# A change to a kernel

A Trainium2 kernel in raw Bass. Each change is traced through the code before it is run; then its result is given, and at the end why.

## The inputs

From the reference program:

~~~python
kernel_name = 'mk_macaron_d1_jaxref_r8_33ad34'
_drawn_inputs = setup_inputs
def setup_inputs(seed: int=0):
    np.random.seed(seed)
    _w = jnp.asarray
    def _L0_attn_setup():
        import jax, jax.numpy as jnp
        import numpy as np
        D_MODEL = 256
        NUM_HEADS = 16
        HEAD_DIM = D_MODEL // NUM_HEADS
        SCALE = HEAD_DIM ** (-0.5)
        ALPHA = 1.0
        key = jax.random.key(seed)
        ks = jax.random.split(key, 9)
        B, T = (2, 256)
        s = 0.02
        w = lambda k: jax.random.normal(k, (D_MODEL, D_MODEL), jnp.float32) * s
        b = lambda k: jax.random.normal(k, (D_MODEL,), jnp.float32) * s
        return {'x': jax.random.normal(ks[0], (B, T, D_MODEL), jnp.float32), 'q_w': w(ks[1]), 'q_b': b(ks[2]), 'k_w': w(ks[3]), 'k_b': b(ks[4]), 'v_w': w(ks[5]), 'v_b': b(ks[6]), 'o_w': w(ks[7]), 'o_b': b(ks[8])}
    _L0_attn_in = _L0_attn_setup()
    def _L0_ffn_setup():
        import jax, jax.numpy as jnp
        import numpy as np
        TOPK = 2
        NORM_TOPK = True
        SCALE = 1.0
        EPS = 1e-09
        key = jax.random.key(seed)
        ks = jax.random.split(key, 9)
        h, i, E = (256, 128, 16)
        std = 0.02
        return {'x': jax.random.normal(ks[0], (1, 256, h), jnp.float32), 'Wr': jax.random.normal(ks[1], (E, h), jnp.float32) * std, 'bias': jnp.zeros((E,), jnp.float32), 'Wg': jax.random.normal(ks[2], (E, h, i), jnp.float32) * std, 'Wu': jax.random.normal(ks[3], (E, h, i), jnp.float32) * std, 'Wd': jax.random.normal(ks[4], (E, i, h), jnp.float32) * std, 'sWg': jax.random.normal(ks[5], (h, i), jnp.float32) * std, 'sWu': jax.random.normal(ks[6], (h, i), jnp.float32) * std, 'sWd': jax.random.normal(ks[7], (i, h), jnp.float32) * std}
    _L0_ffn_in = _L0_ffn_setup()
    _d = {'L0_attn_x': _L0_attn_in['x'], 'L0_attn_q_w': _L0_attn_in['q_w'], 'L0_attn_q_b': _L0_attn_in['q_b'], 'L0_attn_k_w': _L0_attn_in['k_w'], 'L0_attn_k_b': _L0_attn_in['k_b'], 'L0_attn_v_w': _L0_attn_in['v_w'], 'L0_attn_v_b': _L0_attn_in['v_b'], 'L0_attn_o_w': _L0_attn_in['o_w'], 'L0_attn_o_b': _L0_attn_in['o_b'], 'L0_ffn_Wr': _L0_ffn_in['Wr'], 'L0_ffn_bias': _L0_ffn_in['bias'], 'L0_ffn_Wg': _L0_ffn_in['Wg'], 'L0_ffn_Wu': _L0_ffn_in['Wu'], 'L0_ffn_Wd': _L0_ffn_in['Wd'], 'L0_ffn_sWg': _L0_ffn_in['sWg'], 'L0_ffn_sWu': _L0_ffn_in['sWu'], 'L0_ffn_sWd': _L0_ffn_in['sWd']}
    _x0 = _d['L0_attn_x']
    _d['L0_attn_x'] = jax.random.normal(jax.random.fold_in(jax.random.key(seed), 1), (2, 512, 256), dtype=_x0.dtype)
    del _x0
    return _d
def setup_inputs(seed=0):
    import zlib
    import numpy as np
    out = dict(_drawn_inputs(seed))
    spreads = {'L0_ffn_bias': (0.0, 0.8)}
    factors = {'L0_attn_q_w': 8.0,
     'L0_attn_q_b': 64.0,
     'L0_attn_k_w': 8.0,
     'L0_attn_k_b': 22.548,
     'L0_attn_v_b': 8.0,
     'L0_attn_o_b': 2.954,
     'L0_ffn_Wr': 7.39,
     'L0_ffn_Wg': 6.784,
     'L0_ffn_Wu': 6.694,
     'L0_ffn_Wd': 6.69,
     'L0_ffn_sWg': 4.845,
     'L0_ffn_sWu': 4.753,
     'L0_ffn_sWd': 4.769}
    for name, (base, spread) in spreads.items():
        noise = np.random.default_rng([zlib.crc32(name.encode()), seed]).standard_normal(out[name].shape)
        drawn = base * np.exp(spread * noise) if base else spread * noise
        out[name] = jnp.asarray(drawn.astype(out[name].dtype))
    for name, factor in factors.items():
        out[name] = (out[name] * factor).astype(out[name].dtype)
    return out
~~~

## The kernel

This version passes the check below. Parts that the changes do not touch are left out, as marked.

~~~python
from contextlib import ExitStack
import concourse.bass as bass
from concourse import mybir
ALU = mybir.AluOpType
ACT = mybir.ActivationFunctionType
AX = mybir.AxisListType
F32 = mybir.dt.float32
F32R = mybir.dt.float32r
BF16 = mybir.dt.bfloat16
F16 = mybir.dt.float16
I32 = mybir.dt.int32
# ... lines 12 to 18 stand in the diff
    N = B * SEQ
    NT = N // P
    KT = D // P
    NP_ = NT // 2
    H, HD = 16, 16
    QT = SEQ // P
    NB = (2 * N + E * (P - 1)) // P
    G = 4
    NG = B * H // G
    RING = 4
# ... lines 29 to 32 left out
    XW = D + 1
    NOWHERE = 1 << 29
    STK = 6 * HD
    STM = STK + 2
    STD = STM + 3
    VW = HD + 1
    assert (P, KT, F, NB, QT) == (128, 2, 128, 31, 4)
# ... lines 40 to 46 stand in the diff
        def sb(name, shape, dt=F32, to=ctx):
            return to.enter_context(nc.sbuf_tensor(name, shape, dt))
        def sem(name):
            return ctx.enter_context(nc.semaphore(name))
        bank = [ctx.enter_context(nc.psum_tensor(f"bank{i}", [P, 512], F32)) for i in range(8)]
        wh = sb("wh", [P, E + 1, WE], F32R)
        r0 = ExitStack()
        w_raw = sb("w_raw", [P, E + 1, WE], F32, r0)
        r0.close()
        wl = sb("wl", [P, E + 1, WE], F32R)
        rw = [sb(f"rw_{i}", [P, KT, E], F32R) for i in "hl"]
        rw_s = sb("rw_s", [P, KT, E])
        res = sb("res", [P, NT, D])
# ... lines 60 to 66 left out
        stats = sb("stats", [P, NT, 6])
        mv = sb("mv", [P, NT, 2])
        rstd = sb("rstd", [P, NT])
# ... lines 70 to 78 stand in the diff
        rb = sb("rb", [P, E])
        dn = sb("dn", [P, E])
        kk = sb("kk", [P, NT])
# ... lines 82 to 87 left out
        gate = sb("gate", [P, 2, NT])
        nblk = sb("nblk", [P, E])
        base = sb("base", [P, E])
# ... lines 91 to 94 left out
        r1 = ExitStack()
        xnT = [sb(f"xnT_{i}", [P, KT, N], F32R, r1) for i in "hl"]
        r1.close()
        r1 = ExitStack()
        sb("below_wa", [P, 2 * KT * N], F32, r1)
        r0 = ExitStack()
        wa_raw = [sb(f"wa_raw{j}", [P, KT, D], F32, r0) for j in "qkv"]
        r0.close()
        wa_l = [sb(f"wa{j}_l", [P, KT, D], F32R, r1) for j in "qkv"]
        wa = [[sb(f"wa{j}_h", [P, KT, D], F32R, r1), wa_l[j]] for j in range(3)]
# ... lines 105 to 110 stand in the diff
        xT = [[sb(f"xT{j}_{i}", [P, KT, P], F32R, r2) for i in "hl"] for j in range(2)]
        sg = [sb(f"sg{i}", [P, F], F32, r2) for i in range(2)]
        hm = [sb(f"hm{i}", [P, F], F32, r2) for i in range(2)]
        hT = [[sb(f"hT{j}_{i}", [P, P], F32R, r2) for i in "hl"] for j in range(2)]
        ysb = [sb(f"ysb{i}", [P, D], F32, r2) for i in range(RING)]
        zeros = sb("zeros", [P, XW], F32, r2)
        lgT = sb("lgT", [E, N], F32, r2)
        lg = sb("lg", [P, NT, E], F32, r2)
        pr = sb("pr", [P, NT, E], F32, r2)
        tmp = sb("tmp", [P, NT, E], F32, r2)
        oh = sb("oh", [P, 2, NT, E], F32, r2)
# ... lines 122 to 128 stand in the diff
        r3 = ExitStack()
        pq = [sb(f"pq{i}", [P, 512], F32, r3) for i in range(2)]
        part = [sb(f"part{j}", [P, 3, SEQ], BF16, r3) for j in range(3)]
        for t in (0, NT // 2):
            part.append(xn[:, t:t + 4, :].rearrange("p t d -> p (t d)")[:, 0:3 * SEQ // 2].bitcast(BF16)
                        .rearrange("p (i t) -> p i t", i=3))
        r3.close()
        r3 = ExitStack()
        junk = [sb(f"junk{i}", [P, 512], BF16, r3) for i in range(3)]
        negm = [sb(f"negm{i}", [P, 2, G * QT], BF16, r3) for i in range(2)]
        mmax = [sb(f"mmax{i}", [P, G * QT], F32, r3) for i in range(2)]
        mT = [sb(f"mT{i}", [2 * G * QT, P], BF16, r3) for i in range(2)]
        rc = sb("rc", [P, QT, G], F32, r3)
        osb = [sb(f"osb{i}", [P, 512], F32, r3) for i in range(2)]
        wo_h = sb("wo_h", [P, KT, D], F32R, r3)
        r0 = ExitStack()
        wo_raw = sb("wo_raw", [P, KT, D], F32, r0)
        r0.close()
        wo = [wo_h, sb("wo_l", [P, KT, D], F32R, r3)]
        r3.close()
        sb("below_v", [P, 3584], F32)
        V = sb("V", [P, NT, H * VW + 16])
        s_x = [sem(f"s_x{r}") for r in range(NP_)]
        s_small = sem("s_small")
        s_const = sem("s_const")
# ... lines 154 to 157 left out
        s_rw = sem("s_rw")
# ... lines 159 to 161 left out
        s_pool = sem("s_pool")
# ... lines 163 to 189 left out
        s_ysh = sem("s_ysh")
        s_ye = sem("s_ye")
# ... lines 192 to 203 stand in the diff
        s_qk = sem("s_qk")
        s_ph = sem("s_ph")
        s_pr = sem("s_pr")
        s_pm = sem("s_pm")
# ... lines 208 to 225 left out
        s_wo = sem("s_wo")
        s_o = sem("s_o")
# ... lines 228 to 234 stand in the diff
        off = [512, 1024, 896]
        LEAD = 6
# ... lines 237 to 239 left out
        def three(eng, to, xs, ws, ins):
            terms = [(k, a, b) for k in range(KT) for a, b in ((0, 0), (0, 1), (1, 0))] if ins is None else ins
            for i, (k, a, b) in enumerate(terms):
                mm = eng.matmul(to, xs(k, a), ws(k, b), start=i == 0, stop=i == len(terms) - 1)
# ... lines 244 to 251 left out
        def _(sp):
            def load_x(r):
                sp.dma_start(res[:, 2 * r:2 * r + 2, :], x_v[:, 2 * r:2 * r + 2, :]).then_inc(s_x[r], 16)
            def load_expert(q):
                sp.dma_start(w_raw[:, order[q], :], experts[order[q]]).then_inc(s_w[q], 16)
            for r in range(NP_):
                load_x(r)
            sp.dma_start(rw_s[:], r_w).then_inc(s_small, 16)
            sp.dma_start(rb[:], r_b.partition_broadcast(P)).then_inc(s_small, 16)
# ... lines 261 to 268 stand in the diff
                load_expert(q)
            sp.wait_ge(s_zero, 3)
            sp.dma_start(slots_x.rearrange("(p a) d -> p a d", p=P),
                         zeros[:, None, :].to_broadcast([P, NB, XW])).then_inc(s_fill, 16)
            for q in range(6, E + 1):
                load_expert(q)
            def blocks(f):
                def load(q, r):
                    sp.dma_start(xb[r][:], slots_x[bass.ds((q * RING + r) * P, P), :]).then_inc(s_xb[r], 16)
                def step(q, r):
                    sp.wait_ge(s_xt, q * RING + (r + f * NB + 1))
                    sp.wait_ge(s_yi, q * RING + (r + f * NB + 1))
                    load(q + 1, r)
                for i in range(4):
                    sp.wait_ge(s_sc[i], 16 * NT // 2 * (f + 1))
                for b in range(RING):
                    load(0, b)
                with sp.Fori(0, NB // RING - 1) as n:
# ... lines 287 to 290 left out
            def load_results(f):
                for r in range(RING):
                    sp.wait_ge(s_ys[r], 16 * ((NB - r + RING - 1) // RING) * (f + 1))
                rows_v = results.rearrange("(f k t p) d -> f t p k d", f=2, k=2, p=P)
                for t in range(NT):
                    if t >= 4:
                        sp.wait_ge(s_cmb, NT * f + t - 3)
                    sp.dma_start(yg[t % 4][:], rows_v[f, t]).then_inc(s_yg[t % 4], 16)
            def attention():
                def store_parts(it):
                    sp.wait_ge(s_pl, it + 1)
                    c, m, op = it // 4, it // 2 % 2, it % 2
                    sp.dma_start(parts_d[op, m, c].rearrange("i p t -> p i t"), part[it % 5][:])\
                        .then_inc(s_pd[it], 16)
                def load_stacks(g):
                    c, hg = g // 4, g % 4
                    for it in (4 * c + hg // 2 * 2, 4 * c + hg // 2 * 2 + 1):
                        sp.wait_ge(s_pd[it], 16)
                    if g >= 3:
                        sp.wait_ge(s_st, 3 * G * (g - 2))
                    for op, stk in ((1, stk_k), (0, stk_q)):
                        row = 0
                        for a, n in ((0, 3), (1, 2), (2, 1)):
                            src = parts_d[op, hg // 2, c].rearrange("i (d h) t -> d i h t", d=HD)
                            src = src[:, :, hg % 2 * G:(hg % 2 + 1) * G, :].rearrange("d i h t -> d i (h t)")
                            src = src[:, a:a + 1, :].to_broadcast([HD, n, G * SEQ]) if op else src[:, 0:n, :]
                            dst = stk[g % 3][row:row + n * HD, :, :].rearrange("p h t -> p (h t)")
# ... lines 318 to 326 stand in the diff
                    sp.dma_start(dst, mT[g % 2][:]).then_inc(s_mr[g % 2], 16)
                for it in (0, 1):
                    store_parts(it)
                load_stacks(0)
# ... lines 331 to 337 stand in the diff
                    store_parts(it)
                load_stacks(2)
# ... lines 340 to 350 left out
            for t in range(NT):
                sp.wait_ge(s_cmb, NT + t + 1)
                sp.dma_start(out_v[:, t, :], res[:, t, :]).then_inc(s_out, 16)
            sp.wait_ge(s_out, 16 * NT)
        @block.gpsimd
        def _(pool):
            steps = [0]
            def link(ins):
                steps[0] += 1
                ins.then_inc(s_pool, 1)
                pool.wait_ge(s_pool, steps[0])
            pool.memset(eps[:], EPS_LN).then_inc(s_zero, 1)
            pool.memset(zeros[:, 0:D], 0.0).then_inc(s_zero, 1)
            pool.memset(zeros[:, D:XW].bitcast(I32), NOWHERE).then_inc(s_zero, 1)
            link(pool.memset(ident[:], 0.0))
            pool.affine_select(out=ident[:], in_=ident[:], compare_op=ALU.not_equal, fill=1.0, base=0,
                               pattern=[[-1, P]], channel_multiplier=1).then_inc(s_const, 1)
# ... lines 368 to 374 left out
            link(pool.affine_select(out=lt[:], in_=lt[:], compare_op=ALU.is_gt, fill=0.0, base=0,
                                    pattern=[[1, E], [-1, E]], channel_multiplier=0))
            link(pool.memset(ones_b[:], 1.0))
            link(pool.affine_select(out=below_b[:], in_=ones_b[:], compare_op=ALU.is_gt, fill=0.0, base=0,
                                    pattern=[[1, P]], channel_multiplier=-1))
            pool.tensor_copy(ident_b[:], ident[:]).then_inc(s_const, 1)
# ... lines 381 to 386 left out
            def scatter(f):
                for k in range(2):
                    for half in range(2):
# ... lines 390 to 392 left out
                        elif half == 0:
                            pool.wait_ge(s_xn, NP_ * (2 * f + 1))
# ... lines 395 to 400 left out
                        for t in tiles:
                            where = bass.IndirectOffsetOnAxis(ap=slot[:, k, t:t + 1], axis=0)
                            pool.indirect_dma_start(slots_x, where, xn[:, t, :], None)\
                                .then_inc(s_sc[2 * k + half], 16)
            def scatter_results(f):
                def step(b, live):
# ... lines 407 to 409 left out
                    if live[3]:
                        c = b - 3
                        pool.wait_ge(s_ye, f * NB + c + 1)
                        pool.wait_ge(s_yi, f * NB + c + 1)
                        where = bass.IndirectOffsetOnAxis(ap=yi[c % (2 * RING)][:], axis=0)
# ... lines 415 to 448 stand in the diff
            scatter_results(0)
            for it in range(8):
                if it == 3:
                    pool.wait_ge(s_xn, 2 * NP_)
                    pool.wait_ge(s_pl, it)
                    for i in range(3):
                        pool.memset(stk_q[i][STK:STM + 1, :, :], 1.0).then_inc(s_ones, 1)
                    pool.wait_ge(s_ones, 3)
                pool.wait_ge(s_pm, it + 1)
                pool.tensor_tensor(part[it % 5][:, 2, :], pq[it % 2][:], part[it % 5][:, 1, :], ALU.subtract)\
                    .then_inc(s_pl, 1)
            for t in range(NT):
                pool.tensor_tensor(res[:, t, :], res[:, t, :], ob[:], ALU.add).then_inc(s_resb, 1)
            for it in range(3, 8):
                pool.wait_ge(s_pd[it], 16)
            raw = wo_raw[:]
            pool.dma_start(raw, o_w).then_inc(s_wos, 16)
            pool.wait_ge(s_wos, 16)
            link(pool.tensor_copy(wo[0][:], raw))
            pool.tensor_tensor(wo[1][:], raw, wo[0][:].bitcast(F32), ALU.subtract).then_inc(s_wo, 1)
# ... lines 469 to 471 left out
        def _(act):
            def load_table(func):
                act.activation(warm[:], eps[:], func)
            def split_high(q):
                act.wait_ge(s_w[q], 16)
                act.activation(wh[:, order[q], :], w_raw[:, order[q], :], ACT.Copy).then_inc(s_whi, 1)
            def deviation(n, r):
                act.wait_ge(s_mv, NP_ * n + r + 1)
                act.activation(dev[:, 2 * r:2 * r + 2], mv[:, 2 * r:2 * r + 2, 1], ACT.Sqrt, bias=eps[:])\
                    .then_inc(s_dev, 1)
            def turn_high(n, r):
                act.wait_ge(s_tr, NP_ * n + r + 1)
                src = bank[r % 2][:].rearrange("p (k t) -> p k t", k=KT)
                act.activation(xnT[0][:, :, 2 * P * r:2 * P * (r + 1)], src, ACT.Copy).then_inc(s_thi, 1)
            def norm_turns(n, turn):
# ... lines 487 to 494 stand in the diff
                    act.wait_ge(s_hm, j - 1)
                act.activation(sg[par][:], bank[2 + par][:, 0:F], ACT.Silu).then_inc(s_sg, 1)
            def hidden_high(j, par, first):
# ... lines 498 to 500 left out
                act.activation(hT[par][0][:], bank[4 + par][:, 0:P], ACT.Copy).then_inc(s_hth, 1)
            def ffn(f):
                load_table(ACT.Exp)
                for i in range(2):
                    act.wait_ge(s_rt, 2 * f + i + 1)
                    act.activation(lgT[:, i * 512:(i + 1) * 512], bank[2 + i][0:E, :], ACT.Copy).then_inc(s_lt, 1)
                act.wait_ge(s_lg, f + 1)
# ... lines 508 to 520 stand in the diff
                        act.wait_ge(s_xt, f * NB + b + 1)
                        if b < 2:
                            act.wait_ge(s_gu, j - 1)
                        act.activation(xT[b % 2][0][:], bank[b % 2][:, 0:D].rearrange("p (k t) -> p k t", k=KT),
                                       ACT.Copy).then_inc(s_xth, 1)
# ... lines 526 to 528 left out
                        hidden_high(j - 2, j % 2, False)
                over_blocks(step)
# ... lines 531 to 540 stand in the diff
                act.wait_ge(s_qk, it + 1)
                if it >= 5:
                    act.wait_ge(s_pd[it - 5], 16)
                act.activation(part[it % 5][:, 0, :], bank[2 + it % 2][:], ACT.Identity, bias=qkb[:, op, m:m + 1])\
                    .then_inc(s_ph, 1)
            load_table(ACT.Sqrt)
            act.wait_ge(s_qkb, 1)
            for r in range(3):
# ... lines 549 to 562 stand in the diff
                if g >= 2:
                    act.wait_ge(s_otr, g - 1)
                if g == 0:
# ... lines 566 to 577 stand in the diff
            out_of_v(NG - 1)
            for r in range(NP_):
# ... lines 580 to 584 left out
        def _(pe):
            def turn(n, r):
                if r >= 2:
                    pe.wait_ge(s_tlo, NP_ * n + r - 1)
# ... lines 589 to 593 left out
            def rows(t):
# ... lines 595 to 608 left out
            def ffn(f, n):
                for r in range(NP_):
                    pe.wait_ge(s_tlo, NP_ * n + r + 1)
# ... lines 612 to 647 left out
                if f == 0:
                    pe.wait_ge(s_wlo_v, len(VEC_LOWS))
                    pe.wait_ge(s_wlo_p, len(POOL_LOWS))
                whl = [w[:].rearrange("p e n -> p (e n)") for w in (wh, wl)]
                at = {}
                def step(b, live):
# ... lines 654 to 673 left out
                    if live[3]:
                        if f or b >= 5:
                            pe.wait_ge(s_ye, n - 4)
                        down(j - 3, (j - 3) % 2, lambda c: whl[c][:, bass.ds(at[b - 3] + KT * GU, D)])
                over_blocks(step)
            pe.wait_ge(s_const, 1)
            for r in range(NP_):
                pe.wait_ge(s_xn, r + 1)
                turn(0, r)
            pe.wait_ge(s_rw, 2)
            pe.wait_ge(s_const, 2)
            ffn(0, 0)
            def v_products(c):
                for t in range(c * QT, (c + 1) * QT):
                    if t >= 2:
                        pe.wait_ge(s_v, t - 1)
                    three(pe, bank[4 + t % 2][:, 0:D], rows(t), lambda k, b: wa[2][b][:, k, :], None)\
                        .then_inc(s_vp, 1)
            def qk_product(it):
                c, m, op = it // 4, it // 2 % 2, it % 2
                if it >= 2:
                    pe.wait_ge(s_pr, it - 1)
                three(pe, bank[2 + it % 2][:], lambda k, a: wa[op][a][:, k, m * P:(m + 1) * P],
                      lambda k, b: xnT[b][:, k, c * SEQ:(c + 1) * SEQ], None).then_inc(s_qk, 1)
            for c in range(B):
                for r in (2 * c, 2 * c + 1):
# ... lines 700 to 706 stand in the diff
                for it in range(4 * c, 4 * c + 4):
                    qk_product(it)
            v_products(1)
            def score(n, i):
                g, u, num = n // G, n % G, QT * n + QT - 1 - i
                if n % G == 0 and i == QT - 1:
# ... lines 713 to 715 left out
                pe.matmul(bank[s_bank[num % 3]][:, 0:(i + 1) * P], stk_k[g % 3][0:STK, u, i * P:(i + 1) * P],
                          stk_q[g % 3][0:STK, u, 0:(i + 1) * P], start=True, stop=True).then_inc(s_s, 1)
            def scores_t(n, i):
# ... lines 719 to 723 left out
                q, k = stk_q[g % 3], stk_k[g % 3]
                if i == 0:
                    pe.matmul(bank[2][:], ident_b[:], dec_d[:, None, :].to_broadcast([P, QT, P]), start=True,
                              stop=False, skip_group_check=True)
                    for j in range(QT):
                        tile = slice(j * P, (j + 1) * P)
                        mm = pe.matmul(bank[2][:, tile], q[0:STM, u, tile], k[0:STM, u, tile], start=False,
# ... lines 731 to 737 left out
            def maxima_turn(g):
# ... lines 739 to 741 left out
                pe.transpose(bank[7][:].bitcast(BF16)[0:2 * G * QT, 0:P], negm[g % 2][:].rearrange("p a n -> p (a n)"),
                             ident_b[:]).then_inc(s_mt, 1)
            def times_v(g, j):
# ... lines 745 to 749 left out
                for behind_it in (False, True)[0:1 + (j < QT - 1)]:
                    lo, hi, at = ((j + 1) * P, SEQ, off[j]) if behind_it else (j * P, (j + 1) * P, j * P)
                    for u in range(G):
                        n, h = G * g + u, G * hg + u
                        mm = pe.matmul(bank[6][32 * u:32 * u + 32, lo:hi], V[:, c * QT + j, h * VW:h * VW + 32],
                                       ct[n % 6][:, at:at + hi - lo], start=j == 0, stop=not behind_it,
                                       skip_group_check=True)
                if j == QT - 1:
                    mm.then_inc(s_pv, 1)
            def out_turn(g):
# ... lines 760 to 763 left out
                for i in range(QT):
                    mm = pe.transpose(bank[7][:, i * P:(i + 1) * P], osb[g % 2][:, i * P:(i + 1) * P], ident[:])
# ... lines 766 to 772 stand in the diff
                    pe.wait_ge(s_ones, 3)
                    pe.wait_ge(s_dec, 96)
                for i in range(QT):
                    if 0 <= ahead < NH:
                        score(ahead, QT - 1 - i)
# ... lines 778 to 785 left out
            for r in range(NP_):
                pe.wait_ge(s_att, 4 * (r // 2 + 1))
                turn(2, r)
            pe.wait_ge(s_tlo, 3 * NP_)
            pe.wait_ge(s_wo, 1)
            for t in range(NT):
                if t >= 2:
                    pe.wait_ge(s_res2, t - 1)
                three(pe, bank[2 + t % 2][:, 0:D], rows(t), lambda k, b: wo[b][:, k, :], None).then_inc(s_o, 1)
            for r in range(NP_):
                pe.wait_ge(s_xn, 2 * NP_ + r + 1)
# ... lines 797 to 799 left out
        def _(dve):
            steps = [0]
            def link(ins):
                steps[0] += 1
                ins.then_inc(s_dv, 1)
                dve.wait_ge(s_dv, steps[0])
            def split_low(i):
# ... lines 807 to 809 left out
                dve.tensor_tensor(wl[:, e, :], w_raw[:, e, :], wh[:, e, :].bitcast(F32), ALU.subtract)\
                    .then_inc(s_wlo_v, 1)
            def statistics(r):
                for t in (2 * r, 2 * r + 1):
                    ins = dve.bn_stats(stats[:, t, :], res[:, t, :])
# ... lines 815 to 818 left out
            def normal_rows(n, r):
                dve.wait_ge(s_dev, NP_ * n + r + 1)
                link(dve.reciprocal(rstd[:, 2 * r:2 * r + 2], dev[:, 2 * r:2 * r + 2]))
                for t in (2 * r, 2 * r + 1):
                    ins = dve.tensor_scalar(xn[:, t, 0:D], res[:, t, :], mv[:, t, 0:1], rstd[:, t:t + 1],
                                            ALU.subtract, ALU.mult)
                ins.then_inc(s_xn, 1)
            def turn_low(n, r):
                dve.wait_ge(s_thi, NP_ * n + r + 1)
# ... lines 828 to 840 stand in the diff
                return a.unsqueeze(2).to_broadcast([P, NT, E])
            def over_t(a):
                return a[:, None, :].to_broadcast([P, NT, E])
# ... lines 844 to 850 stand in the diff
                link(red(mx[:], lg[:], AX.X, ALU.max))
                tt(lg[:], lg[:], over_e(mx[:]), ALU.subtract).then_inc(s_lg, 1)
                dve.wait_ge(s_ex, f + 1)
                link(red(mx[:], pr[:], AX.X, ALU.add))
                link(dve.reciprocal(rsum[:], mx[:]))
                link(tt(pr[:], pr[:], over_e(rsum[:]), ALU.mult))
                for k in range(2):
                    src = pr
                    if k:
                        link(dve.scalar_tensor_tensor(out=lg[:].rearrange("p t e -> p (t e)"),
                                                      in0=oh[:, 0].rearrange("p t e -> p (t e)"), scalar=-4.0,
                                                      in1=pr[:].rearrange("p t e -> p (t e)"), op0=ALU.mult,
                                                      op1=ALU.add))
# ... lines 864 to 866 left out
                    link(tt(tmp[:], tmp[:], over_t(dn[:]), ALU.mult))
                    link(red(fst[:], tmp[:], AX.X, ALU.max))
                    link(tt(oh[:, k], over_t(dn[:]), over_e(fst[:]), ALU.is_equal))
                tt(ohs[:], oh[:, 0], oh[:, 1], ALU.add).then_inc(s_oh, 1)
                link(tt(fst[:], top[:, 0, :], top[:, 1, :], ALU.add))
                link(dve.tensor_scalar(fst[:], fst[:], EPS_TOP, None, ALU.add))
# ... lines 873 to 896 left out
                dve.tensor_scalar(bexi[:, 0:NB], bex[:], float(WE), None, ALU.mult).then_inc(s_slot, 1)
            def hidden(j, par):
                dve.wait_ge(s_sg, j + 1)
            def times_up(j, par, first):
# ... lines 901 to 903 left out
                dve.tensor_tensor(hm[par][:], sg[par][:], bank[2 + par][:, F:GU], ALU.mult).then_inc(s_hm, 1)
            def hidden_low(j, par):
                dve.wait_ge(s_hth, j + 1)
                dve.tensor_tensor(hT[par][1][:], bank[4 + par][:, 0:P], hT[par][0][:].bitcast(F32), ALU.subtract)\
                    .then_inc(s_htl, 1)
            def ffn(f):
                route(f)
                for i in range(NT + 3):
# ... lines 912 to 916 left out
                    if 0 <= i - 3 < NT:
                        dve.wait_ge(s_y, j - 2)
                        dve.scalar_tensor_tensor(out=res[:, i - 3, :], in0=bank[6 + (j - 3) % 2][:, 0:D], scalar=0.5,
# ... lines 920 to 925 stand in the diff
                        dve.wait_ge(s_xth, f * NB + b + 1)
                        dve.tensor_tensor(xT[b % 2][1][:], bank[b % 2][:, 0:D].rearrange("p (k t) -> p k t", k=KT),
                                          xT[b % 2][0][:].bitcast(F32), ALU.subtract).then_inc(s_xtl, 1)
# ... lines 929 to 932 left out
                    if live[3]:
                        r = (b - 3) % RING
                        dve.wait_ge(s_y, j - 2)
                        if f or b - 3 >= RING:
                            dve.wait_ge(s_ys[r], 16 * ((NB - r + RING - 1) // RING * f + (b - 3) // RING))
# ... lines 938 to 952 stand in the diff
            def part_rest(it):
                m, op = it // 2 % 2, it % 2
                dve.wait_ge(s_ph, it + 1)
                if it >= 2:
                    dve.wait_ge(s_pl, it - 1)
# ... lines 958 to 993 stand in the diff
            part_rest(3)
            turn_low(1, 2)
            turn_low(1, 3)
            dve.wait_ge(s_vone, 1)
# ... lines 998 to 1001 left out
            def maximum(n, i):
                g, num = n // G, QT * n + QT - 1 - i
                dve.wait_ge(s_s, num + 1)
                w = (i + 1) * P
                dve.tensor_tensor_reduce(junk[num % 3][:, 0:w], bank[s_bank[num % 3]][:, 0:w], dec[:, 512 - w:512], 1.0, NEG,
                                         ALU.add, ALU.max, mmax[g % 2][:, n % G * QT + i:n % G * QT + i + 1])\
                    .then_inc(s_max, 1)
            def normalise(g):
# ... lines 1010 to 1014 left out
                src = bank[7][:].rearrange("p (i u w) -> p i u w", i=QT, w=32)
                link(dve.reciprocal(rc[:], src[:, :, :, HD]))
                to = att[:, c * QT:(c + 1) * QT, hg * G * HD:(hg + 1) * G * HD].rearrange("p i (u w) -> p i u w", w=HD)
                dve.tensor_tensor(to, src[:, :, :, 0:HD], rc[:].unsqueeze(3).to_broadcast([P, QT, G, HD]), ALU.mult)\
                    .then_inc(s_att, 1)
            def maxima_out(n):
                if n % G == 0 and G <= n <= NH:
                    g = n // G - 1
                    dve.wait_ge(s_mt, g + 1)
                    if g >= 2:
# ... lines 1025 to 1031 stand in the diff
                    for i in range(QT):
                        if i == 2:
                            maxima_out(ahead)
                        maximum(ahead, QT - 1 - i)
                else:
                    maxima_out(ahead)
                if ahead % G == G - 1 and ahead < NH:
# ... lines 1039 to 1041 left out
                    dve.wait_ge(s_max, QT * (ahead + 1))
                    link(dve.tensor_scalar(negm[g % 2][:, 0, :], mmax[g % 2][:], -1.0, None, ALU.mult))
                    dve.scalar_tensor_tensor(out=negm[g % 2][:, 1, :], in0=mmax[g % 2][:], scalar=-1.0,
                                             in1=negm[g % 2][:, 0, :], op0=ALU.mult, op1=ALU.subtract)\
# ... lines 1046 to 1048 left out
            for r in range(NP_):
                turn_low(2, r)
            dve.wait_ge(s_resb, NT)
            def projected(r):
                for t in (2 * r, 2 * r + 1):
                    dve.wait_ge(s_o, t + 1)
                    dve.tensor_tensor(res[:, t, :], bank[2 + t % 2][:, 0:D], res[:, t, :], ALU.add)\
                        .then_inc(s_res2, 1)
# ... lines 1057 to 1067 stand in the diff
def kernel(**inputs):
    import numpy as np
    import concourse.bacc as bacc
    from concourse.bass_utils import run_bass_kernel_spmd
    a = {name.removeprefix("L0_"): np.asarray(v) for name, v in inputs.items()}
    given = {"x": a["attn_x"], "v_b": a["attn_v_b"], "o_b": a["attn_o_b"], "r_b": a["ffn_bias"]}
    for i in "qkvo":
        given[f"{i}_w"] = _by_partition(a[f"attn_{i}_w"].T)
    given["q_w"], given["k_w"] = (_heads_inside(given[f"{i}_w"]) for i in "qk")
    given["r_w"] = _by_partition(a["ffn_Wr"].T)
    given["qk_b"] = np.stack([_heads_inside(a[f"attn_{i}_b"]).reshape(-1, P) for i in "qk"]).transpose(2, 0, 1)
    g, u, d = (np.concatenate([a[f"ffn_W{i}"], a[f"ffn_sW{i}"][None]]) for i in "gud")
    n = len(g)
# ... lines 1081 to 1086 stand in the diff
        arrays[f"in_{name}"] = v = np.ascontiguousarray(given[name])
        args.append(nc.dram_tensor(f"in_{name}", v.shape, mybir.dt.from_np(v.dtype), kind="ExternalInput").ap())
    args.append(nc.dram_tensor("out", given["x"].shape, F32, kind="ExternalOutput").ap())
    macaron_kernel(nc, *args)
    r = run_bass_kernel_spmd(nc, [arrays], core_ids=[0])
    return r.results[0]["out"]
~~~

## The check

Each version is built for the chip and then run in the instruction-level simulator with its race detector on. The run must end, and the outputs must be finite and agree with the reference within bounds. A version can fail by a data race, a semaphore race, a deadlock, NaN or inf, wrong values, a read of memory that it has not written, or a refusal by the build. The simulator fills memory that was never written with NaN and refuses most reads of bytes that still belong to an earlier tile. The race detector takes semaphore waits and drains, with what follows from them, as order. Queue order serves between TensorE's matmuls and transposes, except in the row-tile case below; on another engine it does not order a compute instruction's write after an earlier compute instruction's read, whatever the distance. It also counts as data races, when nothing orders them, two engines on one PSUM bank and 32-partition quadrant, reads included; two matmuls from different row tiles of one tiling mode into one bank and quadrant; and two Pool instructions in which different Q7 cores both read or both write the same 16 partitions, the cores being counted from each operand's start partition. A wait on an engine's compute instruction covers its earlier compute instructions. Most reads of SBUF or PSUM bytes last written under another tensor's name are refused, padding included.

## Change 1, to the kernel above

~~~diff
--- before.py
+++ after.py
@@ -12,7 +12,7 @@
 U32 = mybir.dt.uint32
 P = 128
 NEG = -3.0e38
-def macaron_kernel(nc, x, q_w, k_w, v_w, o_w, qk_b, v_b, o_b, r_w, r_b, experts, out):
+def macaron_kernel(nc, x, q_w, k_w, v_w, o_w, qk_b, v_b, o_b, r_w, r_b, experts, masks, out):
     B, SEQ, D = x.shape
     E = experts.shape[0] - 1
     F = experts.shape[2] // 6
@@ -40,7 +40,6 @@
     x_v = x.rearrange("b (t p) d -> p (b t) d", p=P)
     out_v = out.rearrange("b (t p) d -> p (b t) d", p=P)
     slots_x = nc.dram_tensor("slots_x", (NB * P, XW), F32, kind="Internal").ap()
-    rows_d = nc.dram_tensor("rows_d", (5, SEQ), BF16, kind="Internal").ap()
     results = nc.dram_tensor("results", (2 * 2 * N, D), F32, kind="Internal").ap()
     parts_d = nc.dram_tensor("parts_d", (2, KT, B, 3, P, SEQ), BF16, kind="Internal").ap()
     with ExitStack() as ctx:
@@ -70,9 +69,11 @@
         dev = sb("dev", [P, NT])
         warm = sb("warm", [P, 1])
         eps = sb("eps", [P, 1])
-        dec = sb("dec", [P, 512])
+        dec = sb("dec", [P, SEQ + 1])
+        dec_b = dec[:, SEQ:SEQ + 1]
         dec_d = sb("dec_d", [P, P], BF16)
-        dec_b = sb("dec_b", [P, 1])
+        rows_k = sb("rows_k", [3, SEQ], BF16)
+        rows_q = sb("rows_q", [2, SEQ], BF16)
         qkb = sb("qkb", [P, 2, KT])
         vb = sb("vb", [P, D])
         ob = sb("ob", [P, D])
@@ -105,6 +106,9 @@
         r1.close()
         ct = [sb(f"ct{i}", [P, 1280]) for i in range(6)]
         r2 = ExitStack()
+        r0 = ExitStack()
+        masks_s = sb("masks_s", [P, P + SEQ], F32, r0)
+        r0.close()
         yg = [sb(f"yg{i}", [P, 2, D], F32, r2) for i in range(4)]
         xb = [sb(f"xb{i}", [P, XW], F32, r2) for i in range(RING)]
         yi = [sb(f"yi{i}", [P, 1], U32, r2) for i in range(2 * RING)]
@@ -122,7 +126,6 @@
         ohs = sb("ohs", [P, NT, E], BF16, r2)
         big = sb("big", [P, NB * E], F32, r2)
         iota_i = sb("iota_i", [P, 512], I32, r2)
-        rows = sb("rows", [1, 5, SEQ], BF16, r2)
         r2.close()
         stk_k = [sb(f"stk_k{i}", [STD, G, SEQ], BF16) for i in range(3)]
         stk_q = [sb(f"stk_q{i}", [STD, G, SEQ], BF16) for i in range(3)]
@@ -192,12 +195,15 @@
         s_yi = sem("s_yi")
         s_ys = [sem(f"s_ys{i}") for i in range(RING)]
         s_yg = [sem(f"s_yg{i}") for i in range(4)]
+        s_cm0 = sem("s_cm0")
         s_cmb = sem("s_cmb")
         s_was = [sem(f"s_was{i}") for i in range(3)]
+        s_wah = sem("s_wah")
         s_wap = sem("s_wap")
         s_qkb = sem("s_qkb")
         s_vone = sem("s_vone")
         s_ones = sem("s_ones")
+        s_msk = sem("s_msk")
         s_row = sem("s_row")
         s_dec = sem("s_dec")
         s_resb = sem("s_resb")
@@ -228,7 +234,7 @@
         s_res2 = sem("s_res2")
         s_out = sem("s_out")
         order = [E] + list(range(E))
-        POOL_LOWS = range(2, 8)
+        POOL_LOWS = range(2, 11)
         VEC_LOWS = [q for q in range(E + 1) if q not in POOL_LOWS]
         NJ = NT + NB
         behind = {0: (3, 0), 2: (3, 384), 1: (4, 0)}
@@ -261,8 +267,13 @@
             sp.dma_start(qkb[:], qk_b).then_inc(s_small, 16)
             sp.dma_start(vb[:], v_b.partition_broadcast(P)).then_inc(s_small, 16)
             sp.dma_start(ob[:], o_b.partition_broadcast(P)).then_inc(s_small, 16)
+            at = SEQ + 1
+            sp.dma_start(masks_s[:, 0:P], masks[:, at:at + P]).then_inc(s_msk, 16)
+            sp.dma_start(masks_s[0:3, P:P + SEQ], masks[0:3, at + P:at + P + SEQ]).then_inc(s_msk, 16)
+            sp.dma_start(masks_s[32:34, P:P + SEQ], masks[3:5, at + P:at + P + SEQ]).then_inc(s_msk, 16)
             for q in range(3):
                 load_expert(q)
+            sp.dma_start(dec[:], masks[:, 0:at]).then_inc(s_msk, 16)
             for j, w in enumerate((q_w, k_w, v_w)):
                 sp.dma_start(wa_raw[j][:], w).then_inc(s_was[j], 16)
             for q in range(3, 6):
@@ -318,9 +329,9 @@
                             sp.dma_start(dst, src).then_inc(s_stk[g % 3], 16)
                             row += n * HD
                 def decay_rows(i):
-                    dup = rows_d[:, None, :].to_broadcast([5, G, SEQ])
-                    sp.dma_start(stk_k[i][STM:STD, :, :], dup[0:3]).then_inc(s_dec, 16)
-                    sp.dma_start(stk_q[i][STM + 1:STD, :, :], dup[3:5]).then_inc(s_dec, 16)
+                    for to, own in ((stk_k[i][STM:STD, :, :], rows_k), (stk_q[i][STM + 1:STD, :, :], rows_q)):
+                        n = own.shape[0]
+                        sp.dma_start(to, own[:, None, :].to_broadcast([n, G, SEQ])).then_inc(s_dec, 16)
                 def store_maxima(g):
                     sp.wait_ge(s_mts, g + 1)
                     dst = stk_k[g % 3][STK:STM, :, :].rearrange("a u (i t) -> a (u i) t", t=P)
@@ -331,7 +342,7 @@
                 for it in (2, 3, 4):
                     store_parts(it)
                 load_stacks(1)
-                sp.wait_ge(s_row, 16)
+                sp.wait_ge(s_row, 3)
                 for i in range(3):
                     decay_rows(i)
                 for it in (5, 6, 7):
@@ -415,34 +426,9 @@
                         pool.indirect_dma_start(results, where, ysb[c % RING][:], None, bounds_check=4 * N - 1,
                                                 oob_is_err=False).then_inc(s_ys[c % RING], 16)
                 over_blocks(step)
-            link(pool.iota(iota_i[:], pattern=[[1, 512]], base=-384, channel_multiplier=-1))
-            link(pool.tensor_copy(dec[:], iota_i[:]))
-            link(pool.affine_select(out=dec[:], in_=dec[:], compare_op=ALU.is_ge, fill=NEG, base=384,
-                                    pattern=[[-1, 512]], channel_multiplier=1))
-            link(pool.iota(iota_i[:, 0:P], pattern=[[-1, P]], base=0, channel_multiplier=1))
-            link(pool.tensor_copy(dec_d[:], iota_i[:, 0:P]))
-            link(pool.affine_select(out=dec_d[:], in_=dec_d[:], compare_op=ALU.is_ge, fill=NEG, base=0,
-                                    pattern=[[1, P]], channel_multiplier=-1))
-            link(pool.iota(iota_i[:, 0:1], pattern=[[1, 1]], base=1 - P, channel_multiplier=1))
-            pool.tensor_copy(dec_b[:], iota_i[:, 0:1]).then_inc(s_const, 1)
-            link(pool.memset(rows[:], 0.0))
-            for k, lo, hi, value in ((1, 2, 3, -P), (1, 3, 4, -2 * P), (2, 3, 4, -P), (3, 0, 1, 1), (4, 1, 2, 1)):
-                link(pool.memset(rows[:, k, lo * P:hi * P], float(value)))
-            link(pool.iota(iota_i[0:1, :], pattern=[[0, QT], [-1, P]], base=-1, channel_multiplier=0))
-            link(pool.tensor_copy(rows[:, 0, :], iota_i[0:1, :]))
-            pool.dma_start(rows_d[None, :, :], rows[:]).then_inc(s_row, 16)
+            pool.memset(V[:], 1.0).then_inc(s_vone, 1)
             pool.wait_ge(s_small, 80)
             pool.tensor_scalar(qkb[:, 0, :], qkb[:, 0, :], HD ** -0.5, None, ALU.mult).then_inc(s_qkb, 1)
-            for j in range(3):
-                raw = wa_raw[j][:]
-                pool.wait_ge(s_was[j], 16)
-                if j == 0:
-                    link(pool.tensor_scalar(raw, raw, HD ** -0.5, None, ALU.mult))
-                link(pool.tensor_copy(wa[j][0][:], raw))
-                link(pool.tensor_tensor(wa[j][1][:], raw, wa[j][0][:].bitcast(F32), ALU.subtract))
-            pool.nop().then_inc(s_wap, 1)
-            pool.wait_ge(s_row, 16)
-            pool.memset(V[:], 1.0).then_inc(s_vone, 1)
             for q in POOL_LOWS:
                 split_low(q)
             scatter(0)
@@ -487,8 +473,13 @@
                 for r in range(NP_ + 2):
                     if r < NP_:
                         deviation(n, r)
+                    if r == 2 and n == 0:
+                        act.wait_ge(s_small, 80)
+                        act.activation(rw[0][:], rw_s[:], ACT.Copy).then_inc(s_rw, 1)
                     if r >= 2:
                         turn_high(turn, r - 2)
+                        if n == 0:
+                            split_high(r - 2)
             def hidden(j, par, first):
                 act.wait_ge(s_gu, j + 1)
                 if not first:
@@ -508,13 +499,18 @@
                 act.activation(pr[:], lg[:], ACT.Exp).then_inc(s_ex, 1)
                 load_table(ACT.Silu)
                 if f == 0:
-                    for q in range(2, E + 1):
+                    for q in range(NP_, E + 1):
                         split_high(q)
                 for i in range(NT + 2):
                     if i < NT:
                         hidden(f * NJ + i, (f * NJ + i) % 2, i < 2 and not f)
                     if 0 <= i - 1 < NT:
                         hidden_high(f * NJ + i - 1, (f * NJ + i - 1) % 2, i - 1 < 2 and not f)
+                if f == 0:
+                    for j in range(3):
+                        act.wait_ge(s_was[j], 16)
+                        act.activation(wa[j][0][:], wa_raw[j][:], ACT.Copy, scale=1.0 if j else HD ** -0.5)\
+                            .then_inc(s_wah, 1)
                 def step(b, live):
                     j = f * NJ + NT + b
                     if live[0]:
@@ -531,10 +527,10 @@
             act.wait_ge(s_zero, 2)
             load_table(ACT.Sqrt)
             norm_turns(0, 0)
-            act.wait_ge(s_small, 80)
-            act.activation(rw[0][:], rw_s[:], ACT.Copy).then_inc(s_rw, 1)
-            for q in range(2):
-                split_high(q)
+            act.wait_ge(s_msk, 64)
+            act.activation(dec_d[:], masks_s[:, 0:P], ACT.Copy).then_inc(s_row, 1)
+            act.activation(rows_k[:], masks_s[0:3, P:P + SEQ], ACT.Copy).then_inc(s_row, 1)
+            act.activation(rows_q[:], masks_s[32:34, P:P + SEQ], ACT.Copy).then_inc(s_row, 1)
             ffn(0)
             def part_high(it):
                 m, op = it // 2 % 2, it % 2
@@ -549,14 +545,24 @@
                 deviation(1, r)
                 if r < 2:
                     turn_high(1, r)
-            for it in range(3):
+            def part_middle(it):
+                act.wait_ge(s_pr, it + 1)
+                act.activation(part[it % 5][:, 1, :], pq[it % 2][:], ACT.Copy).then_inc(s_pm, 1)
+            part_high(0)
+            for it in (1, 2):
                 part_high(it)
+                part_middle(it - 1)
             deviation(1, 3)
             part_high(3)
+            part_middle(2)
             for r in (2, 3):
                 turn_high(1, r)
-            for it in range(4, 8):
+            part_middle(3)
+            part_high(4)
+            for it in range(5, 8):
                 part_high(it)
+                part_middle(it - 1)
+            part_middle(7)
             load_table(ACT.Exp)
             def out_of_v(g):
                 act.wait_ge(s_pv, g + 1)
@@ -566,12 +572,13 @@
                     for it in range(3, 8):
                         act.wait_ge(s_pd[it], 16)
                 act.activation(osb[g % 2][:], bank[6][:], ACT.Copy).then_inc(s_ot, 1)
+            act.wait_ge(s_msk, 64)
             for n in range(NH):
                 for i, (a, b) in enumerate(((0, 512), (512, 1024), (1024, 1280))):
                     act.wait_ge(s_st, 3 * n + i + 1)
                     if n >= 6 and i == 0:
                         act.wait_ge(s_pv, (n - 6) // G + 1)
-                    act.activation(ct[n % 6][:, a:b], bank[2 + i][:, 0:b - a], ACT.Exp, bias=dec_b[:] if i else 0.0)\
+                    act.activation(ct[n % 6][:, a:b], bank[2 + i][:, 0:b - a], ACT.Exp, bias=dec_b if i else 0.0)\
                         .then_inc(s_exp, 1)
                 if n % G == 2 and n > G:
                     out_of_v(n // G - 1)
@@ -700,7 +707,7 @@
                     pe.wait_ge(s_xn, NP_ + r + 1)
                     turn(1, r)
                 if c == 0:
-                    pe.wait_ge(s_wap, 1)
+                    pe.wait_ge(s_wap, 3)
                 else:
                     v_products(0)
                 pe.wait_ge(s_tlo, NP_ + 2 * c + 2)
@@ -766,7 +773,7 @@
                 mm.then_inc(s_otr, 1)
             pe.wait_ge(s_pr, 8)
             pe.wait_ge(s_v, NT)
-            pe.wait_ge(s_const, 3)
+            pe.wait_ge(s_row, 1)
             for n in range(-LEAD, NH + G):
                 ahead = n + LEAD
                 if n == 0:
@@ -828,13 +835,15 @@
                 src = bank[r % 2][:].rearrange("p (k t) -> p k t", k=KT)
                 at = (slice(None), slice(None), slice(2 * P * r, 2 * P * (r + 1)))
                 dve.tensor_tensor(xnT[1][at], src, xnT[0][at].bitcast(F32), ALU.subtract).then_inc(s_tlo, 1)
-            def norm(n, turn, ready):
+            def norm(n, turn, ready, then=None):
                 for r in range(NP_ + 2):
                     if r < NP_:
                         ready(r)
                         statistics(r)
                     if 1 <= r <= NP_:
                         normal_rows(n, r - 1)
+                    if r == NP_ and then:
+                        then()
                     if r >= 2:
                         turn_low(turn, r - 2)
             def over_e(a):
@@ -844,7 +853,6 @@
             def route(f):
                 dve.wait_ge(s_lr, f + 1)
                 if f == 0:
-                    dve.wait_ge(s_small, 80)
                     dve.wait_ge(s_const, 2)
                 tt, red = dve.tensor_tensor, dve.tensor_reduce
                 link(tt(lg[:], bank[6][:, 0:NT * E].rearrange("p (t e) -> p t e", e=E), over_t(rb[:]), ALU.add))
@@ -920,6 +928,12 @@
                                                  in1=res[:, i - 3, :], op0=ALU.mult, op1=ALU.add).then_inc(s_ysh, 1)
                     if f == 0 and i + 2 < len(VEC_LOWS):
                         split_low(i + 2)
+                if f == 0:
+                    for j in range(3):
+                        dve.wait_ge(s_wah, j + 1)
+                        dve.scalar_tensor_tensor(out=wa[j][1][:], in0=wa_raw[j][:], scalar=1.0 if j else HD ** -0.5,
+                                                 in1=wa[j][0][:].bitcast(F32), op0=ALU.mult, op1=ALU.subtract)\
+                            .then_inc(s_wap, 1)
                 def step(b, live):
                     j = f * NJ + NT + b
                     if live[0]:
@@ -938,15 +952,23 @@
                         dve.tensor_copy(ysb[r][:], bank[6 + (j - 3) % 2][:, 0:D]).then_inc(s_ye, 1)
                 over_blocks(step)
                 dve.wait_ge(s_ysh, NT * (f + 1))
-            def combine(f, t):
-                dve.wait_ge(s_yg[t % 4], 16 * (2 * f + t // 4 + 1))
-                link(dve.scalar_tensor_tensor(out=res[:, t, :], in0=yg[t % 4][:, 0, :], scalar=gate[:, 0, t:t + 1],
-                                              in1=res[:, t, :], op0=ALU.mult, op1=ALU.add))
-                dve.scalar_tensor_tensor(out=res[:, t, :], in0=yg[t % 4][:, 1, :], scalar=gate[:, 1, t:t + 1],
-                                         in1=res[:, t, :], op0=ALU.mult, op1=ALU.add).then_inc(s_cmb, 1)
-            norm(0, 0, lambda r: dve.wait_ge(s_x[r], 16))
-            dve.wait_ge(s_rw, 1)
-            dve.tensor_tensor(rw[1][:], rw_s[:], rw[0][:].bitcast(F32), ALU.subtract).then_inc(s_rw, 1)
+            def combine(f, r):
+                for k in range(2):
+                    for t in (2 * r, 2 * r + 1):
+                        if k == 0:
+                            dve.wait_ge(s_yg[t % 4], 16 * (2 * f + t // 4 + 1))
+                        else:
+                            dve.wait_ge(s_cm0, NT * f + t + 1)
+                        dve.scalar_tensor_tensor(out=res[:, t, :], in0=yg[t % 4][:, k, :],
+                                                 scalar=gate[:, k, t:t + 1], in1=res[:, t, :], op0=ALU.mult,
+                                                 op1=ALU.add).then_inc((s_cm0, s_cmb)[k], 1)
+            def loaded(r):
+                dve.wait_ge(s_x[r], 16)
+            def router_low():
+                dve.wait_ge(s_small, 80)
+                dve.wait_ge(s_rw, 1)
+                dve.tensor_tensor(rw[1][:], rw_s[:], rw[0][:].bitcast(F32), ALU.subtract).then_inc(s_rw, 1)
+            norm(0, 0, loaded, router_low)
             for i in range(2):
                 split_low(i)
             ffn(0)
@@ -958,36 +980,30 @@
                 dve.scalar_tensor_tensor(out=pq[it % 2][:], in0=bank[2 + it % 2][:], scalar=qkb[:, op, m:m + 1],
                                          in1=part[it % 5][:, 0, :], op0=ALU.add, op1=ALU.subtract)\
                     .then_inc(s_pr, 1)
-                dve.wait_ge(s_pr, it + 1)
-                dve.tensor_copy(part[it % 5][:, 1, :], pq[it % 2][:]).then_inc(s_pm, 1)
             def v_rows(c):
                 for t in range(c * QT, (c + 1) * QT):
                     dve.wait_ge(s_vp, t + 1)
                     to = V[:, t, 0:H * VW].rearrange("p (h w) -> p h w", w=VW)[:, :, 0:HD]
                     dve.tensor_tensor(to, bank[4 + t % 2][:, 0:D].rearrange("p (h w) -> p h w", w=HD),
                                       vb[:].rearrange("p (h w) -> p h w", w=HD), ALU.add).then_inc(s_v, 1)
-            for t in (0, 1):
-                combine(0, t)
+            combine(0, 0)
             dve.wait_ge(s_cmb, 2)
             statistics(0)
-            combine(0, 2)
+            combine(0, 1)
             normal_rows(1, 0)
-            turn_low(1, 0)
-            combine(0, 3)
             dve.wait_ge(s_cmb, 4)
             statistics(1)
+            turn_low(1, 0)
             normal_rows(1, 1)
-            combine(0, 4)
+            combine(0, 2)
             turn_low(1, 1)
-            combine(0, 5)
             dve.wait_ge(s_cmb, 6)
             statistics(2)
             normal_rows(1, 2)
             part_rest(0)
             part_rest(1)
-            combine(0, 6)
+            combine(0, 3)
             part_rest(2)
-            combine(0, 7)
             dve.wait_ge(s_cmb, 8)
             statistics(3)
             normal_rows(1, 3)
@@ -1025,7 +1041,7 @@
                         dve.wait_ge(s_mr[g % 2], 16 * (g // 2))
                     dve.tensor_copy(mT[g % 2][:], bank[7][:].bitcast(BF16)[0:2 * G * QT, 0:P]).then_inc(s_mts, 1)
             dve.wait_ge(s_pl, 8)
-            dve.wait_ge(s_const, 3)
+            dve.wait_ge(s_msk, 64)
             for n in range(-LEAD, NH + G + 1):
                 ahead = n + LEAD
                 if 0 <= ahead < NH:
@@ -1057,11 +1073,23 @@
                 dve.wait_ge(s_res2, 2 * r + 2)
             norm(2, 3, projected)
             ffn(1)
-            for t in range(NT):
-                combine(1, t)
-_INS = ["x", "q_w", "k_w", "v_w", "o_w", "qk_b", "v_b", "o_b", "r_w", "r_b", "experts"]
+            for r in range(NP_):
+                combine(1, r)
+_INS = ["x", "q_w", "k_w", "v_w", "o_w", "qk_b", "v_b", "o_b", "r_w", "r_b", "experts", "masks"]
 def _by_partition(a):
     return a.reshape(-1, P, a.shape[1]).transpose(1, 0, 2)
+def _masks():
+    import numpy as np
+    p, c = np.arange(P)[:, None], np.arange(512)[None]
+    behind = np.where(c - 384 <= p, c - 384.0 - p, NEG)
+    diagonal = np.where(p <= c[:, :P], p - 1.0 * c[:, :P], NEG)
+    rows = np.zeros((P, 512))
+    tile = c[0] // P
+    rows[0] = -(c[0] % P + 1)
+    rows[1] = -P * np.maximum(tile - 1, 0)
+    rows[2] = -P * (tile == 3)
+    rows[3], rows[4] = tile == 0, tile == 1
+    return np.concatenate([behind, p - 127.0, diagonal, rows], axis=1).astype(np.float32)
 def _heads_inside(a):
     b = a.reshape(a.shape[:-1] + (-1, 8, 16))
     return b.swapaxes(-1, -2).reshape(a.shape)
@@ -1081,6 +1109,7 @@
     gu = np.stack([w.reshape(n, -1, P, w.shape[2]) for w in (g, u)], axis=3)
     gu = gu.transpose(0, 2, 1, 3, 4).reshape(n, P, -1)
     given["experts"] = np.concatenate([gu, d], axis=2)
+    given["masks"] = _masks()
     nc = bacc.Bacc("TRN2", target_bir_lowering=False, num_devices=1)
     arrays, args = {}, []
     for name in _INS:
~~~

### Trace

1. The hunks in diff order.
 - Signature gains `masks`. `rows_d` goes.
 - `dec` is [P,513] with `dec_b` its last column. `rows_k` and `rows_q` are new bf16 tiles.
 - `masks_s` [P,640] lies at the start of the r2 region. `rows` goes.
 - New semaphores: `s_cm0`, `s_wah`, `s_msk`. `POOL_LOWS` becomes 2..10.
 - SP: four mask DMAs. `decay_rows` reads SBUF after `s_row` 3.
 - Pool: the iota block and the wa split go. The `V` memset comes earlier.
 - ACT: rw and early splits move into `norm_turns`. It adds three mask copies, `wa` high and `part_middle`.
 - PE: waits `s_wap` 3, `s_row` 1.
 - DVE: `router_low`, `wa` low, paired `combine`, reordered attention start, `s_msk` wait.
 - Host: `_masks`.

2. Mask values. Old `dec` was c-384-p, kept where 384-c+p >= 0; `behind` matches. Old `dec_d` was p-c, kept where c >= p; `diagonal` matches. The bias column was p-127, as now. Rows: -(c%P+1); tiles 2 and 3 give -128 and -256; tile 3 gives -128; ones on tile 0, then tile 1. All match. Widths are 512+1+128+512 = 1153, and slices 0:513, 513:641 and 641:1153 fit.

3. Who writes the mask bytes first? `masks_s` columns 0:128 take all partitions; columns 128:640 take partitions 0:3 and 32:34, exactly what ACT reads. Starts 0 and 32 are on quadrants. Four DMAs give 64, and `act.wait_ge(s_msk, 64)` is the full total, so partial DMA counts cannot satisfy it. The `dec` DMA has no SP wait ahead, so ACT cannot stall for ever there.

4. Does `yg` overwrite `masks_s` too early? It takes 2560 bytes over `yg[0]` and part of `yg[1]`. `load_results(0)` waits `s_ys`; those DMAs follow `s_ye` on DVE, then `s_y` on PE, then ACT's hidden work, all after the three copies. Ordered. `rows_k` and `rows_q` lie outside the region. `sp.wait_ge(s_row, 3)` meets three ACT increments; six 16s give `s_dec` 96.

5. `V` is now filled while ffn(0) buffers live. From the r2 start, stk takes 24576 and `below_v` 14336, so `V` starts at 38912. The r2 buffers with 32-byte padding: yg 8192, xb 4224, yi 256, xT 4096, sg and hm 2048, hT 2048, ysb 4096, zeros 1056, lgT 4096, lg/pr/tmp 1536, oh 1024, ohs 256, big 1984, iota_i 2048. The sum is 36960, below 38912. Only the removed `rows` reached `V`, which explains the removed `s_row` wait.

6. Space. The end is set by `V`. Growth is 2048 for the two row tiles plus a few bytes. Visible sizes: wh and wl 104448, res and xn about 16.4 KB, ct 30720, stk through `V` 48128, giving about 200 KB before small tiles. Visible small tiles and masks add about 7.6 KB, under about 208 KiB in all. Some allocations are left out, so the total cannot be formed. No printed line shows an overflow, though the margin may be small.

7. `wa` split. `wa_l[j]` shares bytes with `wa_raw[j]`. ACT writes high from raw with scale 0.25 or 1 after `s_was[j]`. DVE waits `s_wah` j+1, then computes raw times scale minus high in place. The factor is a power of two, so it matches the former values. PE waits `s_wap` 3, the three DVE increments. ACT's copies follow its token loop, which never waits for DVE's `wa` work. No cycle.

8. Router and splits. ACT at r=2 waits small 80, writes rw high, then `turn_high(0,0)` and `split_high(0)`. At r=3, `deviation` needs `s_mv` 4, from DVE's `statistics(3)`, which precedes `turn_low(0,1)`. DVE's `router_low` at r=4 needs `s_rw` 1, already given at ACT's r=2. Splits 0..3 run there and 4..16 in ffn: 17 in order. `VEC_LOWS` is 0,1,11..16, eight entries; two before ffn and i=0..5 inside give eight. The pool does nine. `rb` is read after `router_low`'s small wait.

9. `s_const` now reaches 2 by the printed lines. PE and DVE waits of 3 are gone; `dec_d` is covered by `s_row` 1, its own first increment, and `dec` by `s_msk` 64. Left-out lines hold no printed wait of 3.

10. `part_middle`. For it=0: `s_pr` 1, ACT copies `pq[0]`, `s_pm` 1, pool subtracts, `s_pl` 1. DVE's `part_rest(2)` rewrites `pq[0]` after `s_pl` 1, which implies ACT's read. For it=7: `s_pl` 6 covers it=5. `part[it%5][:,1]` for it=5 follows ACT's own `s_pd[0]` wait in `part_high(5)`. DVE's `junk` over `pq` waits `s_pl` 8.

11. Deadlock across the new ACT order? DVE's `part_rest(1)` needs ph 2, given before ACT's middle(0). `part_rest(2)` needs pl 1, from middle(0), which needs pr 1. ACT's `deviation(1,3)` needs `statistics(3)`, after `part_rest(2)`: ph 3 is already issued. `part_high(3)` needs pr 2; middle(2) needs pr 3. `turn_high(1,2)` needs `s_xn` 7 and PE past qk 0..3, whose last wait is pr 2. middle(3) needs pr 4, from `part_rest(3)`, issued before `turn_low(1,2)`. For it=7, `s_pd[2]` needs pl 3 only. Acyclic on the printed lines; DVE's lines 998 to 1001 are left out.

12. `combine(f, r)`. For r=0: cm0 becomes 1, 2; k=1 waits 1 then 2, so each res write has landed before it is read. For f=1, t=7 it waits 16, the total of two rounds. The yg reload for t=4 waits `s_cmb` 1, after both reads of `yg[0]`. `combine(0,2)` takes t=4,5, reloaded after cmb 1 and 2. Statistics waits 2, 4, 6, 8 match. The Trainium skill's VectorE page says the DRAIN does not make a same-engine read after write safe; these waits supply the order.

13. Do stack loads overwrite yg still in use? `stk_k[0]` covers yg 0 and 1, last read in `combine(0,2)`, before pr 1. `stk_k[1]` covers yg 2 and 3, read in `combine(0,3)` before `part_rest(2)`; `load_stacks(1)` follows `s_pl` 5. Pool's `stk_q` memset waits `s_xn` 8. Ordered.

14. Weighing: no fault was met. The riskiest new access is the early `V` memset, closed by 36960 below 38912; next is `pq` reuse, closed by `dve.wait_ge(s_pl, it - 1)`. Remaining doubt lies in the space total and left-out lines. The forecast is a pass.

Verdict before the run: it passes the check (chance of passing: 85 in 100).

### Result

The version passed the check.

## Why change 1 passed

A near version failed with a data race:

~~~text
RaceCondition: Single-core race (core 0)
WRITE(V) without proper synchronization with prior op WRITE(masks_s) that updates s_msk to 32, but this WRITE only waited on s_msk >= 0. The prior op is SDMA packets on HWDGE queue of SP (qSPDynamicHW) engines 0,1,2 (#10 on engine 0).
Prior Instruction I-62 :  SP DMACopy out=[dt.float32@masks_s_set+128:[[640, 3], [1, 512]]] in=[dt.float32@in_masks_set+641:[[1153, 3], [1, 512]]] queue=qSPDynamicHW mode=Copy oob_is_err=True cce_op=AluOpType.bypass single_packet=False ant_dge_precooked=True  update:S[s_msk]+=16
[cut]
~~~

From that version to this one:

~~~diff
--- before.py
+++ after.py
@@ -107,4 +107,7 @@
         ct = [sb(f"ct{i}", [P, 1280]) for i in range(6)]
         r2 = ExitStack()
+        r0 = ExitStack()
+        masks_s = sb("masks_s", [P, P + SEQ], F32, r0)
+        r0.close()
         yg = [sb(f"yg{i}", [P, 2, D], F32, r2) for i in range(4)]
         xb = [sb(f"xb{i}", [P, XW], F32, r2) for i in range(RING)]
@@ -124,5 +127,4 @@
         big = sb("big", [P, NB * E], F32, r2)
         iota_i = sb("iota_i", [P, 512], I32, r2)
-        masks_s = sb("masks_s", [P, P + SEQ], F32, r2)
         r2.close()
         stk_k = [sb(f"stk_k{i}", [STD, G, SEQ], BF16) for i in range(3)]
~~~

The riskiest new access is `pool.memset(V[:], 1.0)`, which now runs before the expert phase with no wait on `s_msk`. It is safe only if nothing live in the `r2` region reaches `V`. Counted from the start of `r2` in bytes per partition, the printed buffers end at 36960. `V` starts at 38912, which is 24576 for the six stacks plus 14336 for `below_v`.

`masks_s` is 2560 bytes. The near version appended it after `iota_i`, so it ran from 36960 to 39520 and covered the first 608 bytes of `V`. The message names that pair: `WRITE(V)` against `WRITE(masks_s)`, the DMA into three partitions that takes `s_msk` to 32, while the memset had waited for 0.

This version places the tile under `r0` and calls `r0.close()`, so it shares bytes with `yg` at the start of `r2` and ends at 2560. The later `yg` loads are ordered behind ACT's three mask copies. These precede `ffn(0)`, DVE executes `dve.wait_ge(s_ex, f + 1)` before any `s_ye`, and the loads wait on `s_ys`.

The deciding rule is in the check: semaphore waits and drains, with what follows from them, count as order. The message applies it, and the offsets come from the code.

On a chip. No chip run of this version is shown, and a pass in the simulator leaves that open.

The trace in hindsight. The forecast was right. Step 5 decided it: 36960 lies below 38912. Together with step 4, which puts `masks_s` over `yg[0]` and part of `yg[1]`, it closes the early memset, the access that broke in the near version. One detail of step 6 is false: `dec` with its extra column takes the bytes that `dec` and the old `dec_b` took together, so the printed growth is the 2048 bytes of the two row tiles and no more. The other steps hold. Step 4 named PE and ACT links that rest partly on left-out lines; the printed wait on `s_ex` gives the same order. Step 6 could not form the space total, and step 11 left DVE's lines 998 to 1001 open. The pass settles that the build found space and that the simulated run ended.

To carry over. When a change removes a wait and moves a memset earlier, add up in bytes where the buffers live at that time end against where the memset tile starts. For a tile moved onto another's bytes, follow the waits from its last read to that buffer's first write.
